# A change to a kernel

A Trainium2 kernel in Tile for eight cores. Each change is traced through the code before it is run; then its result is given, and at the end why.

## The inputs

From the reference program:

~~~python
kernel_name = 'mk_flamingo_gated_d1_seqx_r4_6cda47'
~~~

The reference program's inputs, by name, type and shape, before any split over the cores:

~~~text
x: bfloat16 [16, 256, 512]
ctx_2048: bfloat16 [16, 256, 512]
g_xattn: bfloat16 [1]
g_ffn: bfloat16 [1]
L0_xattn_time_decay: bfloat16 [512]
L0_xattn_time_first: bfloat16 [512]
L0_ffn_gate_w: bfloat16 [8, 512]
L0_ffn_wd: bfloat16 [8, 128, 512]
L0_ffn_bd: bfloat16 [8, 128]
L0_ffn_wu: bfloat16 [8, 512, 128]
L0_ffn_bu: bfloat16 [8, 512]
L0_ffn_ws_d: bfloat16 [128, 512]
L0_ffn_bs_d: bfloat16 [128]
L0_ffn_ws_u: bfloat16 [512, 128]
L0_ffn_bs_u: bfloat16 [512]
~~~

## The kernel

This version passes the check below.

~~~python
from concourse import mybir
from concourse.replica_groups import get_cc_xor_peer_info
BF = mybir.dt.bfloat16
F32 = mybir.dt.float32
ET = mybir.EngineType
ALU = mybir.AluOpType
ACT = mybir.ActivationFunctionType
AX = mybir.AxisListType
SHARD = ("core_a", "core_b", "hbm")
GROUPS = [list(range(8))]
LIFT = 30.0
def input_shard_spec():
    return {
        "x": (SHARD, None, None),
        "ctx_2048": (SHARD, None, None),
        "L0_ffn_wd": (SHARD, None, None),
        "L0_ffn_wu": (SHARD, None, None),
    }
def kernel(tc, ins, outs):
    nc = tc.nc
    V, S, P, T = nc.vector, nc.scalar, nc.gpsimd, nc.tensor
    out = outs[0]
    with (
        tc.sbuf_pool(name="const", bufs=1) as cp,
        tc.sbuf_pool(name="work", bufs=2) as wp,
        tc.psum_pool(name="ps", bufs=1) as pp,
    ):
        x_tok = cp.tile([128, 2, 2, 512], BF, name="x_tok")
        v_tok = cp.tile([128, 2, 2, 512], BF, name="v_tok")
        xr = ins["x"].rearrange("b (j p) c -> p b j c", p=128)
        vr = ins["ctx_2048"].rearrange("b (j p) c -> p b j c", p=128)
        sm = cp.tile([17, 128], BF, name="sm")
        gate8 = cp.tile([8, 512], BF, name="gate8")
        wd_n = cp.tile([128, 2, 512], BF, name="wd_n")
        wu_n = cp.tile([128, 2, 4, 128], BF, name="wu_n")
        brow = cp.tile([9, 512], BF, name="brow")
        gbc = cp.tile([128, 2], BF, name="gbc")
        r4 = lambda a: a.rearrange("(a p) -> a p", p=128)
        nc.sync.dma_start(out=x_tok[:, 0], in_=xr[:, 0])
        nc.scalar.dma_start(out=sm[0:4, :], in_=r4(ins["L0_xattn_time_first"]))
        nc.sync.dma_start(out=v_tok[:, 0], in_=vr[:, 0])
        nc.scalar.dma_start(out=sm[4:8, :], in_=r4(ins["L0_xattn_time_decay"]))
        nc.sync.dma_start(out=x_tok[:, 1], in_=xr[:, 1])
        nc.scalar.dma_start(out=gbc[:, 0:1], in_=ins["g_xattn"][:].partition_broadcast(128))
        nc.scalar.dma_start(out=gbc[:, 1:2], in_=ins["g_ffn"][:].partition_broadcast(128))
        nc.sync.dma_start(out=wd_n[:, 0], in_=ins["L0_ffn_wd"][0])
        nc.sync.dma_start(out=v_tok[:, 1], in_=vr[:, 1])
        nc.sync.dma_start(out=wu_n[:, 0], in_=ins["L0_ffn_wu"][0].rearrange("(a p) b -> p a b", p=128))
        nc.sync.dma_start(out=sm[8:16, :], in_=ins["L0_ffn_bd"][:])
        nc.sync.dma_start(out=sm[16:17, :], in_=r4(ins["L0_ffn_bs_d"]))
        nc.sync.dma_start(out=wd_n[:, 1], in_=ins["L0_ffn_ws_d"][:])
        nc.sync.dma_start(out=wu_n[:, 1], in_=ins["L0_ffn_ws_u"].rearrange("(a p) b -> p a b", p=128))
        nc.sync.dma_start(out=gate8[:], in_=ins["L0_ffn_gate_w"][:])
        nc.sync.dma_start(out=brow[0:8, :], in_=ins["L0_ffn_bu"][:])
        nc.sync.dma_start(out=brow[8:9, :], in_=ins["L0_ffn_bs_u"].rearrange("(a p) -> a p", a=1))
        epsc = cp.tile([128, 1], F32, name="epsc")
        identf = cp.tile([128, 128], F32, name="identf")
        identb = cp.tile([128, 128], BF, name="identb")
        onesb = cp.tile([128, 128], BF, name="onesb")
        onec = cp.tile([128, 1], F32, name="onec")
        tg = cp.tile([128, 2], F32, name="tg")
        c12 = cp.tile([128, 2, 4], F32, name="c12")
        wdec = cp.tile([128, 4], F32, name="wdec")
        st = cp.tile([128, 4, 6], F32, name="st")
        mv = cp.tile([128, 4, 2], F32, name="mv")
        rs1 = cp.tile([128, 4], F32, name="rs1")
        nm1 = cp.tile([128, 4], F32, name="nm1")
        o_t = cp.tile([128, 4, 512], BF, name="o_t")
        gath = cp.tile([128, 4, 8, 512], BF, name="gath")
        k_tok = cp.tile([128, 2, 2, 512], BF, name="k_tok")
        wsum = cp.tile([128, 2], F32, name="wsum")
        wjunk = cp.tile([128, 512], BF, name="wjunk")
        sjunk = cp.tile([128, 512], BF, name="sjunk")
        negm = cp.tile([128, 4], F32, name="negm")
        mhalf = cp.tile([128, 2], F32, name="mhalf")
        gT_b = cp.tile([128, 4, 8], BF, name="gT_b")
        wd_c = cp.tile([128, 2, 512], BF, name="wd_c")
        wmine = cp.tile([128, 2, 512], BF, name="wmine")
        wsh = cp.tile([128, 2, 512], BF, name="wsh")
        wall = cp.tile([128, 8, 1024], BF, name="wall")
        gateT = cp.tile([128, 4, 9], F32, name="gateT")
        gmean = cp.tile([128, 8], F32, name="gmean")
        bdT = cp.tile([128, 9], F32, name="bdT")
        eu = cp.tile([128, 4], F32, name="eu")
        tgh = cp.tile([128, 1], F32, name="tgh")
        tt, qq = [], []
        for b in range(2):
            sh = dict(EE=([128, 2, 4, 256], BF), vT=([128, 4, 256], BF), EV=([128, 2, 4, 256], BF),
                      Aa=([128, 4, 257], F32), Bb=([128, 4, 257], F32), M=([128, 4], F32), b12=([128, 2, 4], F32))
            tt.append({n: cp.tile(shape, dt, name=n + str(b)) for n, (shape, dt) in sh.items()})
        for q in range(4):
            sh = dict(num=([128, 4, 128], F32), den=([128, 4, 128], F32), x1T=([128, 4, 128], F32),
                      x1b=([128, 4, 128], BF), hT=([128, 4, 128], BF), lgT=([9, 128], F32), st2=([128, 6], F32),
                      mv2=([128, 2], F32), vv=([128, 1], F32), r2=([128, 1], F32), rbc=([128, 128], BF),
                      lg=([128, 8], F32), top=([128, 8], F32), dd=([128, 8], F32), mk=([128, 8], F32),
                      hs=([128, 1], F32), comb=([128, 9], BF), combT=([9, 128], BF))
            qq.append({n: cp.tile(shape, dt, name=n + "q" + str(q)) for n, (shape, dt) in sh.items()})
        def ln1_stats(b, j):
            V.bn_stats(st[:, 2 * b + j, :], x_tok[:, b, j, :])
        def ln1_aggr(b):
            sl = slice(2 * b, 2 * b + 2)
            for j in range(2):
                V.bn_aggr(mv[:, 2 * b + j, :], st[:, 2 * b + j, :])
            S.activation(rs1[:, sl], mv[:, sl, 1], ACT.Ln, bias=epsc[:])
            S.activation(rs1[:, sl], rs1[:, sl], ACT.Exp, scale=-0.5)
            P.tensor_scalar(negm[:, sl], mv[:, sl, 0], -1.0, 0.0, ALU.mult, ALU.add)
        def ln1_k(b, j):
            i = 2 * b + j
            if b == 0:
                V.tensor_scalar(k_tok[:, b, j, :], x_tok[:, b, j, :], mv[:, i, 0:1], rs1[:, i:i + 1],
                                ALU.subtract, ALU.mult)
            else:
                P.tensor_tensor(nm1[:, i:i + 1], negm[:, i:i + 1], rs1[:, i:i + 1], ALU.mult)
                P.tensor_scalar(k_tok[:, b, j, :], x_tok[:, b, j, :], rs1[:, i:i + 1], nm1[:, i:i + 1],
                                ALU.mult, ALU.add)
        def tr(src, b, h, name):
            ps = pp.tile([128, 2, 256], F32, name=name, tag="tr", bufs=3)
            for c2 in range(2):
                ct = 2 * h + c2
                for j in range(2):
                    T.matmul(ps[:, c2, j * 128:(j + 1) * 128], src[:, b, j, ct * 128:(ct + 1) * 128], identb[:],
                             start=True, stop=True)
            return ps
        def st_kt(b, h):
            tt[b]["kT", h] = tr(k_tok, b, h, "kT")
        def st_max(b, h):
            t, cs = tt[b], slice(2 * h, 2 * h + 2)
            V.tensor_reduce(t["M"][:, cs], t["kT", h][:], AX.X, ALU.max)
            V.tensor_tensor(t["b12"][:, :, cs], c12[:, :, cs],
                            t["M"][:, cs].unsqueeze(1).to_broadcast([128, 2, 2]), ALU.subtract)
        def st_exp(b, h, a, c2):
            t, ct = tt[b], 2 * h + c2
            S.activation(t["EE"][:, a, ct, :], t["kT", h][:, c2, :], ACT.Exp, bias=t["b12"][:, a, ct:ct + 1])
        def st_eu(b, ct):
            P.tensor_scalar(tt[b]["EE"][:, 1, ct, :], tt[b]["EE"][:, 0, ct, :], eu[:, ct:ct + 1], 0.0,
                            ALU.mult, ALU.add)
        def st_pv(b, h):
            tt[b]["pv", h] = tr(v_tok, b, h, "pv")
        def st_vT(b, h):
            S.copy(tt[b]["vT"][:, 2 * h:2 * h + 2, :], tt[b]["pv", h][:])
        wb = lambda ct: wdec[:, ct:ct + 1].to_broadcast([128, 256])
        def js(q):
            return slice((q % 2) * 128, (q % 2) * 128 + 128)
        def scan(buf, src, q):
            t, j = tt[q // 2], q % 2
            for ct in range(4):
                init = 0.0 if j == 0 else t[buf][:, ct, 128:129]
                V.tensor_tensor_scan(t[buf][:, ct, 1 + 128 * j:129 + 128 * j],
                                     wdec[:, ct:ct + 1].to_broadcast([128, 128]), src[:, ct, js(q)], init,
                                     ALU.mult, ALU.add)
        def st_scanB(q):
            t = tt[q // 2]
            scan("Bb", t["EE"][:, 0], q)
        def st_denadd(q):
            t = tt[q // 2]
            if q % 2 == 0:
                P.tensor_copy(t["Bb"][:, :, 0:1], t["EE"][:, 0, :, 0:1])
            P.tensor_tensor(qq[q]["den"][:], t["Bb"][:, :, js(q)], t["EE"][:, 1, :, js(q)], ALU.add)
        def st_EV(q, a, eng):
            t = tt[q // 2]
            eng.tensor_tensor(t["EV"][:, a, :, js(q)], t["EE"][:, a, :, js(q)], t["vT"][:, :, js(q)], ALU.mult)
        def st_scanA(q):
            scan("Aa", tt[q // 2]["EV"][:, 0], q)
        def st_numadd(q):
            t = tt[q // 2]
            if q % 2 == 0:
                P.tensor_copy(t["Aa"][:, :, 0:1], t["EV"][:, 0, :, 0:1])
            P.tensor_tensor(qq[q]["num"][:], t["Aa"][:, :, js(q)], t["EV"][:, 1, :, js(q)], ALU.add)
        def st_den(q):
            den = qq[q]["den"][:]
            S.activation(den, den, ACT.Ln)
            S.activation(den, den, ACT.Exp, scale=-1.0)
        def st_px(q):
            ps = pp.tile([128, 4, 128], F32, name="px", tag="tr", bufs=3)
            for ct in range(4):
                T.matmul(ps[:, ct, :], x_tok[:, q // 2, q % 2, ct * 128:(ct + 1) * 128], identb[:],
                         start=True, stop=True)
            qq[q]["px"] = ps
        def st_x1(q):
            t = qq[q]
            V.scalar_tensor_tensor(t["num"][:], t["num"][:], tg[:, 0:1], t["den"][:], ALU.mult, ALU.mult)
            V.tensor_tensor(t["x1T"][:], t["num"][:], t["px"][:], ALU.add)
        def st_x1b(q):
            P.tensor_copy(qq[q]["x1b"][:], qq[q]["x1T"][:])
        def st_wc(s):
            S.activation(wjunk[:], wd_n[:, s], ACT.Identity, scale=-1.0 / 512, accum_out=wsum[:, s:s + 1])
            P.tensor_scalar(wd_c[:, s], wd_n[:, s], 1.0, wsum[:, s:s + 1], ALU.mult, ALU.add)
        def st_wt(s):
            pw = pp.tile([128, 2, 512], BF, name="pw", tag="acc", bufs=2)
            for ct in range(4):
                T.transpose(pw[:, 1, ct * 128:(ct + 1) * 128], wu_n[:, s, ct], identb[:])
            for ct in range(4):
                T.transpose(pw[:, 0, ct * 128:(ct + 1) * 128], wd_c[:, s, ct * 128:(ct + 1) * 128], identb[:])
            return pw
        def st_gate():
            ps_g = pp.tile([128, 4, 8], F32, name="ps_g", tag="down", bufs=2)
            for ct in range(4):
                T.matmul(ps_g[:, ct, :], gate8[:, ct * 128:(ct + 1) * 128], identb[:8, :8], start=True, stop=True)
            S.copy(gT_b[:], ps_g[:])
            ps_m = pp.tile([128, 8], F32, name="ps_m", tag="small", bufs=1)
            for ct in range(4):
                T.matmul(ps_m[:], onesb[:], gT_b[:, ct, :], start=(ct == 0), stop=(ct == 3))
            S.activation(gmean[:], ps_m[:], ACT.Copy, scale=1.0 / 512)
            P.tensor_tensor(gateT[:, :, 1:9], gT_b[:], gmean[:].unsqueeze(1).to_broadcast([128, 4, 8]), ALU.subtract)
            ps_b = pp.tile([128, 9], F32, name="ps_b", tag="small", bufs=1)
            T.matmul(ps_b[:], sm[:], identb[:17, 8:17], start=True, stop=True)
            S.copy(bdT[:], ps_b[:])
        def r_logits(q):
            t = qq[q]
            t["ps_l"] = pp.tile([9, 128], F32, name="ps_l", tag="small", bufs=1)
            for ct in range(4):
                T.matmul(t["ps_l"][:], gateT[:, ct, :], t["x1T"][:, ct, :], start=(ct == 0), stop=(ct == 3))
            S.copy(t["lgT"][:], t["ps_l"][:])
        def r_tok(q):
            t = qq[q]
            t["ps_x"] = pp.tile([128, 512], BF, name="ps_x", tag="tr", bufs=3)
            for ct in range(4):
                T.transpose(t["ps_x"][:, ct * 128:(ct + 1) * 128], t["x1b"][:, ct, :], identb[:])
        def r_bn(q):
            t = qq[q]
            V.bn_stats(t["st2"][:], t["ps_x"][:])
            V.bn_aggr(t["mv2"][:], t["st2"][:])
        def r_pow(q):
            t = qq[q]
            P.tensor_scalar(t["vv"][:], t["mv2"][:, 1:2], 1e-5, 1.0, ALU.add, ALU.mult)
            P.tensor_tensor(t["r2"][:], t["vv"][:], mhalf[:, 0:1], ALU.pow)
        def r_top(q):
            t = qq[q]
            ps_t = pp.tile([128, 9], F32, name="ps_t", tag="small", bufs=1)
            T.matmul(ps_t[:], t["lgT"][:], identf[:9, :9], start=True, stop=True)
            V.tensor_copy(t["lg"][:], ps_t[:, 1:9])
            V.max(t["top"][:], t["lg"][:])
            V.tensor_scalar(t["hs"][:], t["top"][:, 0:1], t["top"][:, 1:2], -0.5, ALU.add, ALU.mult)
            V.tensor_scalar(t["mk"][:], t["lg"][:], t["top"][:, 1:2], tgh[:], ALU.is_ge, ALU.mult)
            V.tensor_scalar(t["dd"][:], t["lg"][:], t["hs"][:], None, ALU.add)
        def r_rbc(q):
            t = qq[q]
            ps_r = pp.tile([128, 128], F32, name="ps_r", tag="tr", bufs=3)
            T.matmul(ps_r[:], t["r2"][:].to_broadcast([128, 128]), identf[:], start=True, stop=True)
            S.copy(t["rbc"][:], ps_r[:])
        def r_h(q):
            t = qq[q]
            V.tensor_tensor(t["hT"][:], t["x1b"][:], t["rbc"][:].unsqueeze(1).to_broadcast([128, 4, 128]), ALU.mult)
        def r_comb(q):
            t = qq[q]
            S.activation(t["dd"][:], t["dd"][:], ACT.Tanh, scale=t["r2"][:])
            V.scalar_tensor_tensor(t["comb"][:, 0:8], t["dd"][:], 1.0, t["mk"][:], ALU.add, ALU.mult)
        def r_combT(q):
            t = qq[q]
            ps_c = pp.tile([9, 128], F32, name="ps_c", tag="small", bufs=1)
            T.matmul(ps_c[:], t["comb"][:], identb[:], start=True, stop=True)
            S.copy(t["combT"][:], ps_c[:])
        def w_down(e, ct):
            t = wall[:, e, :] if e < 8 else wsh[:].rearrange("p a f -> p (a f)")
            return t[:, ct * 128:(ct + 1) * 128]
        def w_up(e):
            return wall[:, e, 512:1024] if e < 8 else wsh[:, 1, :]
        GRP = [[0, 1, 2, 3], [4, 5, 6], [7, 8]]
        def f_res(q):
            t = qq[q]
            t["acc"] = pp.tile([128, 512], F32, name="acc", tag="acc", bufs=2)
            for ct in range(4):
                T.matmul(t["acc"][:, ct * 128:(ct + 1) * 128], t["x1b"][:, ct, :], identb[:],
                         start=(ct == 0), stop=False, skip_group_check=True)
        def f_bias(q):
            t = qq[q]
            T.matmul(t["acc"][:], t["combT"][:], brow[:], start=False, stop=False, skip_group_check=True)
        def f_down(q, g):
            t, es = qq[q], GRP[g]
            pd = pp.tile([128, 4, 128], F32, name="pd", tag="down", bufs=2)
            for i, e in enumerate(es):
                for ct in range(4):
                    T.matmul(pd[:, i, :], w_down(e, ct), t["hT"][:, ct, :], start=(ct == 0), stop=(ct == 3))
            t["g", g] = wp.tile([128, 4, 128], BF, name="g", bufs=3)
            for i, e in enumerate(es):
                S.activation(t["g", g][:, i, :], pd[:, i, :], ACT.Gelu, bias=bdT[:, e:e + 1])
        def f_pc(q, g):
            t = qq[q]
            t["pc", g] = pp.tile([128, 4, 128], F32, name="pc", tag="tr", bufs=3)
            for i, e in enumerate(GRP[g]):
                T.matmul(t["pc", g][:, i, :], t["comb"][:, e:e + 1].to_broadcast([128, 128]), identb[:],
                         start=True, stop=True)
        def f_gw(q, g):
            t, n = qq[q], len(GRP[g])
            t["gw", g] = wp.tile([128, 4, 128], BF, name="gw", bufs=3)
            V.tensor_tensor(t["gw", g][:, :n], t["g", g][:, :n], t["pc", g][:, :n], ALU.mult)
        def f_up(q, g):
            t = qq[q]
            for i, e in enumerate(GRP[g]):
                T.matmul(t["acc"][:], t["gw", g][:, i, :], w_up(e), start=False,
                         stop=(e == 8), skip_group_check=True)
        def f_out(q):
            S.copy(o_t[:, q, :], qq[q]["acc"][:])
        outr = out.rearrange("(r b) (j p) c -> p b j r c", r=8, p=128)
        def gather(q, cc):
            ov = outr[:, q // 2, q % 2]
            for arm in tc.SwitchCoreId([ET.Pool, ET.SP], n=128):
                rank = arm.logical % 8
                if rank != 0:
                    info = get_cc_xor_peer_info(arm.logical, rank)
                    cc.remote_dma(gath[:, q, rank, :], o_t[:, q, :], remote_sem=cc.sems[q], pid=info.peer_pid,
                                  routing_id=info.peer_routing_id, dma_engine_mask=info.peer_dma_mask)
                else:
                    nc.sync.dma_start(out=ov[:, 0, :], in_=o_t[:, q, :])
                    cc.wait_entry_barrier(synchronizes=[gath[:, q, 1:8, :]])
                    tot = sum(bin(get_cc_xor_peer_info(arm.logical ^ r, r).peer_dma_mask).count("1")
                              for r in range(1, 8))
                    cc.wait_inc(cc.sems[q], tot, acquire=[gath[:, q, 1:8, :]])
                    nc.sync.dma_start(out=ov[:, 1:8, :], in_=gath[:, q, 1:8, :])
        def warm(n):
            pwm = pp.tile([128, 512], F32, name="pwm", tag="acc", bufs=2)
            for _ in range(n):
                T.matmul(pwm[:], onesb[:], wm_b[:], start=True, stop=True)
        wm_b = cp.tile([128, 512], BF, name="wm_b")
        with tc.manual_schedule(engines={ET.DVE, ET.Activation, ET.PE, ET.Pool}):
            S.preload_act_table_set("natural_log_exp_and_others")
            V.memset(epsc[:], 1e-5)
            P.memset(identf[:], 1.0)
            P.affine_select(out=identf[:], in_=identf[:], compare_op=ALU.is_equal, fill=0.0, base=0,
                            pattern=[[-1, 128]], channel_multiplier=1)
            V.memset(onesb[:], 1.0)
            V.memset(wm_b[:], 0.0)
            V.memset(onec[:], 1.0)
            V.memset(mhalf[:], -0.5)
            V.memset(gateT[:, :, 0:1], 1.0)
            V.tensor_copy(identb[:], identf[:])
            ln1_stats(0, 0)
            ln1_stats(0, 1)
            ln1_aggr(0)
            ln1_stats(1, 0)
            ps_s = pp.tile([128, 8], F32, name="ps_s", tag="small", bufs=1)
            T.matmul(ps_s[:], sm[0:8, :], identb[:8, :8], start=True, stop=True)
            ln1_k(0, 0)
            V.tensor_scalar(c12[:, 0, :], ps_s[:, 0:4], 70.0, 0.0, ALU.min, ALU.max)
            ln1_k(0, 1)
            V.tensor_scalar(c12[:, 0, :], c12[:, 0, :], -1.0, LIFT, ALU.mult, ALU.add)
            V.tensor_scalar(eu[:], ps_s[:, 0:4], 70.0, None, ALU.min)
            V.tensor_tensor(c12[:, 1, :], eu[:], c12[:, 0, :], ALU.add)
            ln1_stats(1, 1)
            st_wc(0)
            S.activation(wdec[:], ps_s[:, 4:8], ACT.Exp)
            S.activation(wdec[:], wdec[:], ACT.Exp, scale=-1.0)
            S.activation(eu[:], eu[:], ACT.Exp)
            st_kt(0, 0)
            st_kt(0, 1)
            st_pv(0, 0)
            st_max(0, 0)
            st_max(0, 1)
            ln1_aggr(1)
            ln1_k(1, 0)
            ln1_k(1, 1)
            for h in range(2):
                for c2 in range(2):
                    st_exp(0, h, 0, c2)
            st_vT(0, 0)
            st_exp(0, 0, 1, 0)
            st_exp(0, 0, 1, 1)
            pw0 = st_wt(0)
            st_pv(0, 1)
            st_vT(0, 1)
            st_exp(0, 1, 1, 0)
            st_exp(0, 1, 1, 1)
            P.tensor_scalar(tg[:], gbc[:], 20.0, 1.0, ALU.min, ALU.mult)
            S.activation(tg[:], tg[:], ACT.Exp, scale=2.0)
            S.activation(tg[:], tg[:], ACT.Ln, bias=onec[:])
            S.activation(tg[:], tg[:], ACT.Exp, scale=-1.0)
            P.tensor_scalar(tg[:], tg[:], -2.0, 1.0, ALU.mult, ALU.add)
            P.tensor_scalar(tgh[:], tg[:, 1:2], 0.5, 0.0, ALU.mult, ALU.add)
            for t in qq:
                P.tensor_copy(t["comb"][:, 8:9], tg[:, 1:2])
            st_scanB(0)
            st_scanB(1)
            st_EV(0, 0, V)
            st_scanA(0)
            st_EV(0, 1, V)
            S.copy(wmine[:], pw0[:])
            st_denadd(0)
            st_numadd(0)
            with tc.collective(replica_groups=GROUPS, shared_outs=[wall[:]], sems=1) as cc:
                inc = cc.remote_dma_broadcast_einops(
                    wall[:], wmine[:].rearrange("p a f -> p (a f)"), remote_sem=cc.sems[0], repeat="R p f -> S p R f")
                cc.wait_inc(cc.sems[0], inc, acquire=[wall[:]])
            st_denadd(1)
            st_kt(1, 0)
            st_px(0)
            st_max(1, 0)
            st_kt(1, 1)
            st_max(1, 1)
            st_gate()
            st_den(0)
            st_exp(1, 0, 0, 0)
            st_exp(1, 0, 0, 1)
            st_x1(0)
            st_x1b(0)
            st_EV(1, 0, V)
            st_scanA(1)
            st_EV(1, 1, V)
            st_numadd(1)
            st_exp(1, 1, 0, 0)
            st_exp(1, 1, 0, 1)
            st_pv(1, 0)
            st_pv(1, 1)
            for ct in range(4):
                st_eu(1, ct)
            r_logits(0)
            r_tok(0)
            st_den(1)
            st_px(1)
            st_scanB(2)
            r_bn(0)
            r_pow(0)
            st_vT(1, 0)
            st_vT(1, 1)
            r_top(0)
            st_x1(1)
            st_x1b(1)
            st_denadd(2)
            st_scanB(3)
            st_denadd(3)
            f_res(0)
            st_wc(1)
            pw1 = st_wt(1)
            r_rbc(0)
            r_h(0)
            st_EV(2, 0, V)
            st_EV(2, 1, P)
            st_den(2)
            st_den(3)
            with tc.collective(replica_groups=GROUPS, shared_outs=[gath[:]], sems=4) as cc:
                S.preload_act_table_set("gelu_and_others")
                r_comb(0)
                f_down(0, 0)
                st_scanA(2)
                st_numadd(2)
                f_pc(0, 0)
                f_down(0, 1)
                r_logits(1)
                r_tok(1)
                r_bn(1)
                r_pow(1)
                f_gw(0, 0)
                r_top(1)
                f_up(0, 0)
                f_pc(0, 1)
                r_combT(0)
                S.copy(wsh[:], pw1[:])
                f_gw(0, 1)
                f_down(0, 2)
                f_pc(0, 2)
                r_rbc(1)
                r_h(1)
                f_bias(0)
                f_up(0, 1)
                f_gw(0, 2)
                r_comb(1)
                st_px(2)
                st_x1(2)
                st_x1b(2)
                f_res(1)
                f_down(1, 0)
                f_up(0, 2)
                f_out(0)
                st_EV(3, 0, V)
                st_EV(3, 1, P)
                st_scanA(3)
                st_numadd(3)
                def ffn(q, nxt, mid=None):
                    f_pc(q, 0)
                    f_down(q, 1)
                    if nxt:
                        r_logits(q + 1)
                        r_tok(q + 1)
                        r_bn(q + 1)
                        r_pow(q + 1)
                    f_gw(q, 0)
                    if nxt:
                        r_top(q + 1)
                    f_up(q, 0)
                    f_pc(q, 1)
                    r_combT(q)
                    f_gw(q, 1)
                    f_down(q, 2)
                    f_pc(q, 2)
                    if nxt:
                        r_rbc(q + 1)
                        r_h(q + 1)
                    f_bias(q)
                    f_up(q, 1)
                    f_gw(q, 2)
                    if nxt:
                        r_comb(q + 1)
                    if mid:
                        mid()
                    if nxt:
                        f_res(q + 1)
                        f_down(q + 1, 0)
                    f_up(q, 2)
                    f_out(q)
                def x1_last():
                    st_px(3)
                    st_x1(3)
                    st_x1b(3)
                ffn(1, True, x1_last)
                ffn(2, True)
                gather(0, cc)
                gather(1, cc)
                ffn(3, False)
                gather(2, cc)
                gather(3, cc)
~~~

## The check

Each version is built for the chip and then run in the instruction-level simulator with its race detector on. The run must end, and the outputs must be finite and agree with the reference within bounds. A version can fail by a data race, a semaphore race, a deadlock, NaN or inf, wrong values, a read of memory that it has not written, or a refusal by the build. The simulator fills memory that was never written with NaN and refuses most reads of bytes that still belong to an earlier tile. Tile gives a tile its slot at its first write; tiles of one tag take their slots in the order in which the code first writes them, while other ready work may be reordered; a deadlock over slots is found when the kernel is built.

## Change 1, to the kernel above

~~~diff
--- before.py
+++ after.py
@@ -44,13 +44,13 @@
         nc.scalar.dma_start(out=gbc[:, 0:1], in_=ins["g_xattn"][:].partition_broadcast(128))
         nc.scalar.dma_start(out=gbc[:, 1:2], in_=ins["g_ffn"][:].partition_broadcast(128))
         nc.sync.dma_start(out=wd_n[:, 0], in_=ins["L0_ffn_wd"][0])
+        nc.sync.dma_start(out=wu_n[:, 0], in_=ins["L0_ffn_wu"][0].rearrange("(a p) b -> p a b", p=128))
+        nc.sync.dma_start(out=gate8[:], in_=ins["L0_ffn_gate_w"][:])
+        nc.sync.dma_start(out=wd_n[:, 1], in_=ins["L0_ffn_ws_d"][:])
         nc.sync.dma_start(out=v_tok[:, 1], in_=vr[:, 1])
-        nc.sync.dma_start(out=wu_n[:, 0], in_=ins["L0_ffn_wu"][0].rearrange("(a p) b -> p a b", p=128))
+        nc.sync.dma_start(out=wu_n[:, 1], in_=ins["L0_ffn_ws_u"].rearrange("(a p) b -> p a b", p=128))
         nc.sync.dma_start(out=sm[8:16, :], in_=ins["L0_ffn_bd"][:])
         nc.sync.dma_start(out=sm[16:17, :], in_=r4(ins["L0_ffn_bs_d"]))
-        nc.sync.dma_start(out=wd_n[:, 1], in_=ins["L0_ffn_ws_d"][:])
-        nc.sync.dma_start(out=wu_n[:, 1], in_=ins["L0_ffn_ws_u"].rearrange("(a p) b -> p a b", p=128))
-        nc.sync.dma_start(out=gate8[:], in_=ins["L0_ffn_gate_w"][:])
         nc.sync.dma_start(out=brow[0:8, :], in_=ins["L0_ffn_bu"][:])
         nc.sync.dma_start(out=brow[8:9, :], in_=ins["L0_ffn_bs_u"].rearrange("(a p) -> a p", a=1))
         epsc = cp.tile([128, 1], F32, name="epsc")
@@ -170,6 +170,8 @@
             den = qq[q]["den"][:]
             S.activation(den, den, ACT.Ln)
             S.activation(den, den, ACT.Exp, scale=-1.0)
+        def st_recip(q):
+            V.reciprocal(qq[q]["den"][:], qq[q]["den"][:])
         def st_px(q):
             ps = pp.tile([128, 4, 128], F32, name="px", tag="tr", bufs=3)
             for ct in range(4):
@@ -192,16 +194,18 @@
             for ct in range(4):
                 T.transpose(pw[:, 0, ct * 128:(ct + 1) * 128], wd_c[:, s, ct * 128:(ct + 1) * 128], identb[:])
             return pw
-        def st_gate():
+        def st_gate1():
             ps_g = pp.tile([128, 4, 8], F32, name="ps_g", tag="down", bufs=2)
             for ct in range(4):
                 T.matmul(ps_g[:, ct, :], gate8[:, ct * 128:(ct + 1) * 128], identb[:8, :8], start=True, stop=True)
             S.copy(gT_b[:], ps_g[:])
+        def st_gate2():
             ps_m = pp.tile([128, 8], F32, name="ps_m", tag="small", bufs=1)
             for ct in range(4):
                 T.matmul(ps_m[:], onesb[:], gT_b[:, ct, :], start=(ct == 0), stop=(ct == 3))
             S.activation(gmean[:], ps_m[:], ACT.Copy, scale=1.0 / 512)
             P.tensor_tensor(gateT[:, :, 1:9], gT_b[:], gmean[:].unsqueeze(1).to_broadcast([128, 4, 8]), ALU.subtract)
+        def st_bdT():
             ps_b = pp.tile([128, 9], F32, name="ps_b", tag="small", bufs=1)
             T.matmul(ps_b[:], sm[:], identb[:17, 8:17], start=True, stop=True)
             S.copy(bdT[:], ps_b[:])
@@ -210,7 +214,8 @@
             t["ps_l"] = pp.tile([9, 128], F32, name="ps_l", tag="small", bufs=1)
             for ct in range(4):
                 T.matmul(t["ps_l"][:], gateT[:, ct, :], t["x1T"][:, ct, :], start=(ct == 0), stop=(ct == 3))
-            S.copy(t["lgT"][:], t["ps_l"][:])
+        def r_lgT(q):
+            S.copy(qq[q]["lgT"][:], qq[q]["ps_l"][:])
         def r_tok(q):
             t = qq[q]
             t["ps_x"] = pp.tile([128, 512], BF, name="ps_x", tag="tr", bufs=3)
@@ -336,7 +341,6 @@
             V.tensor_scalar(c12[:, 0, :], c12[:, 0, :], -1.0, LIFT, ALU.mult, ALU.add)
             V.tensor_scalar(eu[:], ps_s[:, 0:4], 70.0, None, ALU.min)
             V.tensor_tensor(c12[:, 1, :], eu[:], c12[:, 0, :], ALU.add)
-            ln1_stats(1, 1)
             st_wc(0)
             S.activation(wdec[:], ps_s[:, 4:8], ACT.Exp)
             S.activation(wdec[:], wdec[:], ACT.Exp, scale=-1.0)
@@ -346,106 +350,107 @@
             st_pv(0, 0)
             st_max(0, 0)
             st_max(0, 1)
+            ln1_stats(1, 1)
+            for h in range(2):
+                for c2 in range(2):
+                    st_exp(0, h, 0, c2)
             ln1_aggr(1)
             ln1_k(1, 0)
             ln1_k(1, 1)
+            st_vT(0, 0)
+            st_pv(0, 1)
+            st_vT(0, 1)
             for h in range(2):
                 for c2 in range(2):
-                    st_exp(0, h, 0, c2)
-            st_vT(0, 0)
-            st_exp(0, 0, 1, 0)
-            st_exp(0, 0, 1, 1)
-            pw0 = st_wt(0)
-            st_pv(0, 1)
-            st_vT(0, 1)
-            st_exp(0, 1, 1, 0)
-            st_exp(0, 1, 1, 1)
+                    st_exp(0, h, 1, c2)
             P.tensor_scalar(tg[:], gbc[:], 20.0, 1.0, ALU.min, ALU.mult)
             S.activation(tg[:], tg[:], ACT.Exp, scale=2.0)
             S.activation(tg[:], tg[:], ACT.Ln, bias=onec[:])
             S.activation(tg[:], tg[:], ACT.Exp, scale=-1.0)
-            P.tensor_scalar(tg[:], tg[:], -2.0, 1.0, ALU.mult, ALU.add)
-            P.tensor_scalar(tgh[:], tg[:, 1:2], 0.5, 0.0, ALU.mult, ALU.add)
-            for t in qq:
-                P.tensor_copy(t["comb"][:, 8:9], tg[:, 1:2])
+            pw0 = st_wt(0)
+            S.copy(wmine[:], pw0[:])
             st_scanB(0)
             st_scanB(1)
             st_EV(0, 0, V)
             st_scanA(0)
             st_EV(0, 1, V)
-            S.copy(wmine[:], pw0[:])
             st_denadd(0)
+            P.tensor_scalar(tg[:], tg[:], -2.0, 1.0, ALU.mult, ALU.add)
+            P.tensor_scalar(tgh[:], tg[:, 1:2], 0.5, 0.0, ALU.mult, ALU.add)
             st_numadd(0)
+            st_gate1()
+            st_kt(1, 0)
+            st_kt(1, 1)
+            st_max(1, 0)
+            st_max(1, 1)
+            st_den(0)
+            st_px(0)
+            st_gate2()
+            st_x1(0)
+            st_exp(1, 0, 0, 0)
+            st_exp(1, 0, 0, 1)
+            st_exp(1, 1, 0, 0)
+            st_exp(1, 1, 0, 1)
             with tc.collective(replica_groups=GROUPS, shared_outs=[wall[:]], sems=1) as cc:
                 inc = cc.remote_dma_broadcast_einops(
                     wall[:], wmine[:].rearrange("p a f -> p (a f)"), remote_sem=cc.sems[0], repeat="R p f -> S p R f")
                 cc.wait_inc(cc.sems[0], inc, acquire=[wall[:]])
             st_denadd(1)
-            st_kt(1, 0)
-            st_px(0)
-            st_max(1, 0)
-            st_kt(1, 1)
-            st_max(1, 1)
-            st_gate()
-            st_den(0)
-            st_exp(1, 0, 0, 0)
-            st_exp(1, 0, 0, 1)
-            st_x1(0)
             st_x1b(0)
+            st_pv(1, 0)
             st_EV(1, 0, V)
             st_scanA(1)
             st_EV(1, 1, V)
-            st_numadd(1)
-            st_exp(1, 1, 0, 0)
-            st_exp(1, 1, 0, 1)
-            st_pv(1, 0)
-            st_pv(1, 1)
-            for ct in range(4):
-                st_eu(1, ct)
             r_logits(0)
+            r_lgT(0)
             r_tok(0)
             st_den(1)
-            st_px(1)
-            st_scanB(2)
+            st_pv(1, 1)
             r_bn(0)
             r_pow(0)
+            for t in qq:
+                P.tensor_copy(t["comb"][:, 8:9], tg[:, 1:2])
+            st_numadd(1)
             st_vT(1, 0)
             st_vT(1, 1)
             r_top(0)
-            st_x1(1)
-            st_x1b(1)
-            st_denadd(2)
-            st_scanB(3)
-            st_denadd(3)
-            f_res(0)
-            st_wc(1)
-            pw1 = st_wt(1)
+            for ct in range(4):
+                st_eu(1, ct)
+            st_px(1)
+            st_scanB(2)
             r_rbc(0)
             r_h(0)
-            st_EV(2, 0, V)
-            st_EV(2, 1, P)
+            f_res(0)
+            st_x1(1)
+            st_denadd(2)
+            st_x1b(1)
+            st_wc(1)
+            st_bdT()
             st_den(2)
-            st_den(3)
             with tc.collective(replica_groups=GROUPS, shared_outs=[gath[:]], sems=4) as cc:
                 S.preload_act_table_set("gelu_and_others")
                 r_comb(0)
                 f_down(0, 0)
+                f_pc(0, 0)
+                r_combT(0)
+                pw1 = st_wt(1)
+                f_down(0, 1)
+                st_EV(2, 0, V)
+                st_EV(2, 1, P)
                 st_scanA(2)
                 st_numadd(2)
-                f_pc(0, 0)
-                f_down(0, 1)
+                f_gw(0, 0)
                 r_logits(1)
+                r_lgT(1)
                 r_tok(1)
                 r_bn(1)
                 r_pow(1)
-                f_gw(0, 0)
-                r_top(1)
+                f_pc(0, 1)
                 f_up(0, 0)
-                f_pc(0, 1)
-                r_combT(0)
                 S.copy(wsh[:], pw1[:])
                 f_gw(0, 1)
                 f_down(0, 2)
+                r_top(1)
                 f_pc(0, 2)
                 r_rbc(1)
                 r_h(1)
@@ -454,8 +459,10 @@
                 f_gw(0, 2)
                 r_comb(1)
                 st_px(2)
+                st_scanB(3)
                 st_x1(2)
                 st_x1b(2)
+                st_denadd(3)
                 f_res(1)
                 f_down(1, 0)
                 f_up(0, 2)
@@ -464,22 +471,25 @@
                 st_EV(3, 1, P)
                 st_scanA(3)
                 st_numadd(3)
-                def ffn(q, nxt, mid=None):
+                def ffn(q, nxt, mid=None, mid2=None):
                     f_pc(q, 0)
+                    r_combT(q)
                     f_down(q, 1)
+                    f_gw(q, 0)
+                    if mid2:
+                        mid2()
                     if nxt:
                         r_logits(q + 1)
+                        r_lgT(q + 1)
                         r_tok(q + 1)
                         r_bn(q + 1)
                         r_pow(q + 1)
-                    f_gw(q, 0)
+                    f_pc(q, 1)
+                    f_up(q, 0)
+                    f_gw(q, 1)
+                    f_down(q, 2)
                     if nxt:
                         r_top(q + 1)
-                    f_up(q, 0)
-                    f_pc(q, 1)
-                    r_combT(q)
-                    f_gw(q, 1)
-                    f_down(q, 2)
                     f_pc(q, 2)
                     if nxt:
                         r_rbc(q + 1)
@@ -500,10 +510,10 @@
                     st_px(3)
                     st_x1(3)
                     st_x1b(3)
-                ffn(1, True, x1_last)
-                ffn(2, True)
+                ffn(1, True, x1_last, lambda: st_recip(3))
                 gather(0, cc)
                 gather(1, cc)
+                ffn(2, True)
+                gather(2, cc)
                 ffn(3, False)
-                gather(2, cc)
                 gather(3, cc)
~~~

### Trace

1. Hunks in order.
 - Sync-queue loads into `wu_n`, `gate8`, `wd_n`, `sm` and `v_tok[:, 1]` are reordered.
 - `st_recip` is new: VectorE, in place on `den`.
 - `st_gate` splits into `st_gate1` (tag `down`), `st_gate2` (tag `small`, `gateT`) and `st_bdT` (tag `small`). `r_logits` splits off `r_lgT`.
 - `ln1_stats(1, 1)` moves later. The b=0 exps move: all a=0, then `vT` and `pv(0,1)`, then a=1.
 - `tg`/`tgh`/`comb[:, 8:9]` and the `wmine` copy move. `kT(1)`, `px(0)`, the gate work, `x1(0)` and the b=1 exps now precede the first collective.
 - `st_scanB(3)`, `st_denadd(3)` and `st_wt(1)` move inside the second collective. `st_den(3)` is gone.
 - `ffn` gets `mid2` and an earlier `r_combT`. The gathers move one FFN earlier.

2. Loads. Each has the same source, destination and shape as before. All are issued ahead of the readers in program order, and Tile places the waits from tile accesses. `ps_s` reads only `sm[0:8]`, and `st_bdT` reads all 17 rows, whose four loads are all still present.

3. Tag `tr`, three slots, first trips. First writes run `kT00, kT01, pv00, pv01`. Does `pv01` find a slot? ACT order is four exps with a=0, `vT(0,0)`, `vT(0,1)`, then the a=1 exps. Both `kT` tiles are therefore live until after `vT(0,1)`, which needs `pv01`. If `pv01` had to take `kT00`'s slot, this would be a cycle. Slots, however, come from a free pool at first write, and `S.copy(tt[b]["vT"]..., tt[b]["pv", h][:])` for h=0 ends `pv00` before `pv01`. That slot is free, with no dependence on the a=1 exps.

4. Next in `tr`: `kT10, kT11, px0`. Live are `kT00, kT01, pv01`, released by `vT(0,1)` and the a=1 exps. Those ACT instructions need only earlier PE and DVE work. Then `pv10, ps_x0, pv11` take the slots of `px0` (ended by `st_x1(0)`), `kT10` and `kT11` (ended by `st_exp(1,*,0,*)`; b=1 uses `st_eu` instead of a=1 exps). `px1` waits for `r_bn(0)` or `vT(1,0)`; neither needs `px1`. `ps_r0` comes with `px1` still live, because `x1(1)` sits behind `r_h(0)` on DVE. It takes one of the slots left by `ps_x0`, `pv10`, `pv11`, all ended by earlier instructions. No cycle forms.

5. `tr` inside the collective: `pc00, ps_x1, pc01, pc02, ps_r1, px2`. DVE order is `gw00, bn(1), gw01, top(1), h(1), gw02, comb(1), scanB(3), x1(2)`. At `pc02`, `gw00` and `bn(1)` have ended two tiles. At `px2`, at most `pc02` and `ps_r1` hold slots. In `ffn(1)` the sequence is `pc10, ps_x2, pc11, pc12, ps_r2, px3`, with `gw10` before `ps_x2`, so it has the same shape. In `ffn(3)` only `pc` tiles appear, each ended by its `gw`.

6. Tag `small`, one slot: `ps_s, ps_m, ps_l0, ps_t0, ps_b, ps_c0, ps_l1, ps_t1`, and onward. Could `r_combT(0)` before `f_down(0, 1)` block? ACT does the tanh, gelu(0,0), `combT`, gelu(0,1), `lgT(1)`. PE does `f_down(0,0)`, `pc`, `ps_c0`, `pw1`, `f_down(0,1)`, `ps_l1`. Each reader follows only work already issued. `ps_t1` now follows `f_down(0,2)`, which needs `wsh`; its copy on ACT waits for `pw1`, issued earlier on PE. In `ffn(q)`, `ps_c` comes after the `ps_t` of q, already copied by `r_top`.

7. Tags `acc` and `down`. `acc` goes `pw0, acc0, pw1, acc1, acc2`. `pw1` takes the slot freed by `S.copy(wmine[:], pw0[:])`, `acc1` the one freed by the `wsh` copy, and `acc2` waits for `f_out(0)`, which precedes `ffn(1)`. `down`: `ps_g` ends at the `gT_b` copy, `pd02` needs gelu(0,0). Both close. The moved transposes land in `pw1`'s own bank, so `acc0`'s open accumulation bits are untouched.

8. Was `den(3)` inverted before its use? The writer is `st_denadd(3)`, after `st_scanB(3)`, both ahead of `ffn(1, True, x1_last, lambda: st_recip(3))`. `mid2` runs after `f_gw(1, 0)`, and `x1_last` runs after `r_comb(2)`. `EE[:, 1]` for q=3 was written whole by `st_eu(1, ct)`, and `Bb` column 128 by `scanB(2)`. For q = 0 to 2, `st_den` is kept. A VectorE reciprocal in SBUF fp32 is legal; the Trainium skill names VectorE for reciprocals. Dropping Ln/Exp here also keeps them out of the gelu table period; `st_den(2)` still precedes `S.preload_act_table_set("gelu_and_others")`.

9. Moved small values. `tg` is final on Pool before `st_numadd(0)`; `st_x1(0)` reads it later. `tgh` precedes `r_top(0)`. `comb[:, 8:9]` is written for all four q before `f_pc` or `combT`, while `r_comb` writes columns 0:8 only. `gateT` columns 1:9 come from `st_gate2`, before `r_logits(0)`; column 0 from the memset. `bdT` comes before the first gelu. `nm1`/`negm` for b=1 follow `ln1_stats(1, 1)` and `ln1_aggr(1)`.

10. Pool and the first collective. The `gateT` subtraction waits on `gmean`, which follows `st_den(0)` on ACT; that needs `denadd(0)`, earlier on Pool. None waits on `wall`. After it, `denadd(1)`, `x1b(0)`, `r_pow(0)`, the comb copies, `numadd(1)` and `st_eu` run. `r_pow(0)` needs `ps_x0`, which needs `x1b(0)`, earlier on the same queue.

11. Gathers. `gather(1, cc)` after `ffn(1)` reads `o_t[:, 1]`, written by `f_out(1)` at that call's end; `gather(2)` follows `f_out(2)`. On rank 0 the wait may hold Pool or SP before `r_pow(3)` of `ffn(2)`. The other ranks' sends for q=0 and 1 do not need rank 0's later work. Each q keeps its own `cc.sems[q]` and `gath[:, q]`, so no wait count can be met by another gather. The barrier's internals are not printed, but the calls and their order by q are unchanged.

12. The `g` and `gw` tags have three slots. `g00, g01, g02` end at their `gw`, and `gw00` ends at `f_up(0,0)`, which now follows `pc01` on PE. `pc01` needs only `comb` and a slot, so nothing is circular.

13. The riskiest new access is `pv(0,1)` with both `kT` tiles still held; `vT(0,0)` freeing `pv00` closes it under free-pool slots. No fault was found elsewhere: every moved read keeps its writer ahead, and the replaced inverse is computed before `x1(3)`. The forecast is a pass, with a slot deadlock as the main remaining doubt.

Verdict before the run: it passes the check (chance of passing: 82 in 100).

### Result

The version passed the check.

## Why change 1 passed

A near version read memory that it had not written, or went out of bounds:

~~~text
concourse.bass_interp.WorkerFailure: Worker process crashed during simulation: 1 (exit code 1), 2 (exit code 1), 4 (exit code 1), 5 (exit code 1), 6 (exit code 1), 7 (exit code 1), 8 (exit code 1)
Worker 1 raised RuntimeError: Attempt to read data for sbuf tensor bdT_155 (id: 40) accessed memory that's uninitialized
(The other workers' errors are in this exception's `raised`, and on stderr.)
~~~

From that version to this one:

~~~diff
--- before.py
+++ after.py
@@ -409,4 +409,6 @@
             r_bn(0)
             r_pow(0)
+            for t in qq:
+                P.tensor_copy(t["comb"][:, 8:9], tg[:, 1:2])
             st_numadd(1)
             st_vT(1, 0)
@@ -424,4 +426,5 @@
             st_x1b(1)
             st_wc(1)
+            st_bdT()
             st_den(2)
             with tc.collective(replica_groups=GROUPS, shared_outs=[gath[:]], sems=4) as cc:
@@ -431,5 +434,4 @@
                 f_pc(0, 0)
                 r_combT(0)
-                st_bdT()
                 pw1 = st_wt(1)
                 f_down(0, 1)
@@ -438,6 +440,4 @@
                 st_scanA(2)
                 st_numadd(2)
-                for t in qq:
-                    P.tensor_copy(t["comb"][:, 8:9], tg[:, 1:2])
                 f_gw(0, 0)
                 r_logits(1)
~~~

The place most likely to break is `bdT`. The change takes its making out of the old `st_gate` and puts it in a separate `st_bdT()`, late in the program. Its first reader is `f_down(0, 0)`, through `S.activation(..., ACT.Gelu, bias=bdT[:, e:e + 1])`. Here `st_bdT()` stands after `st_wc(1)` and before that call, so the read has an earlier writer, `S.copy(bdT[:], ps_b[:])`, to wait for.

The near version called `st_bdT()` after `r_combT(0)`, so `f_down(0, 0)` came first in the code. Semaphores that follow traced dependencies cannot make a reader wait for a writer that comes later. Its message names `bdT_155` as "uninitialized", which fits that move.

The same diff moves `P.tensor_copy(t["comb"][:, 8:9], tg[:, 1:2])`. In the near version it stood after `st_numadd(2)`, yet `r_combT(0)` already multiplied `t["comb"][:]` with all nine columns, while `r_comb` writes only columns 0 to 7. That second fault was likely hidden behind the first, not run on its own. Here the copies come after `r_pow(0)`, ahead of both `r_combT(0)` and `f_pc(0, 2)`.

The rule, write a buffer before its first read in program order, comes from the code's order and from the message.

On a chip. No chip run of this version is shown, and a pass in the simulator leaves that open.

The trace in hindsight. The forecast was right. Step 9 decided it: "`bdT` comes before the first gelu", and `comb[:, 8:9]` is written before `f_pc` or `combT`. Step 13 named `pv(0,1)` as the riskiest access instead; the near version's run points to `bdT`.

Step 1, "The gathers move one FFN earlier", is false for one of four: gathers 0, 1 and 2 move, but `gather(3, cc)` still follows `ffn(3, False)`.

Step 11, "the wait may hold Pool or SP", is false for the `cc.wait_inc` call itself: by default it executes nothing and holds no engine; later accesses to `gath[:, q, 1:8, :]` wait, here the `nc.sync` store, on SP. The step left the barrier's internals open as not printed.

The result settles the slot-deadlock doubt of step 13 for the build and simulator.

To carry over. When a setup helper is split and its parts are moved later, find for each buffer the first reader in program order, hidden uses such as `bias=` and whole-tile operands included, and check that the writer's call still comes before it.
